# A change to a kernel

A Trainium2 kernel in raw Bass. Each change is traced through the code before it is run; then its result is given, and at the end why.

## The inputs

The reference program's inputs, by name, type and shape:

~~~text
x: float32 [2, 1024, 256]
ctx_1024: float32 [2, 77, 256]
mask_Bx1xSxS2_bk1: bool [2, 1, 1024, 77]
mask_Bx1xSxS2_ik1: int32 [2, 1, 1024, 77]
mask_BxSxS2_ik1: int32 [2, 1024, 77]
mask_BxS2_bf1: bool [2, 77]
L0_xattn_Wq: float32 [256, 256]
L0_xattn_bq: float32 [256]
L0_xattn_Wk: float32 [256, 256]
L0_xattn_bk: float32 [256]
L0_xattn_Wv: float32 [256, 256]
L0_xattn_bv: float32 [256]
L0_xattn_Wo: float32 [256, 256]
L0_xattn_bo: float32 [256]
L0_ffn_gate_w: float32 [8, 256]
L0_ffn_gate_b: float32 [8]
L0_ffn_expert_w: float32 [8, 256, 256]
L0_ffn_expert_b: float32 [8, 256]
L1_xattn_wq: float32 [256, 256]
L1_xattn_wk: float32 [256, 256]
L1_xattn_wv: float32 [256, 256]
L1_xattn_wo: float32 [256, 256]
L1_xattn_bo: float32 [256]
L1_ffn_rhs: float32 [256, 256]
L2_xattn_gamma: float32 [256]
L2_xattn_beta: float32 [256]
L2_ffn_gate_weight: float32 [8, 256]
L2_ffn_e_score_correction_bias: float32 [8]
L2_ffn_gate_proj: float32 [8, 128, 256]
L2_ffn_up_proj: float32 [8, 128, 256]
L2_ffn_down_proj: float32 [8, 256, 128]
L3_xattn_Wq: float32 [256, 1024]
L3_xattn_Wk: float32 [256, 256]
L3_xattn_Wv: float32 [256, 256]
L3_xattn_Wo: float32 [1024, 256]
L3_xattn_rel_pos_bias: float32 [16, 768]
L3_ffn_router_w: float32 [256, 8]
L3_ffn_router_b: float32 [8]
L3_ffn_w1: float32 [8, 256, 1024]
L3_ffn_b1: float32 [8, 1024]
L3_ffn_w2: float32 [8, 1024, 256]
L3_ffn_b2: float32 [8, 256]
L3_ffn_ow1: float32 [256, 1024]
L3_ffn_ob1: float32 [1024]
L3_ffn_ow2: float32 [1024, 256]
L3_ffn_ob2: float32 [256]
~~~

## The kernel

This version passes the check below. Parts that the changes do not touch are left out, as marked.

~~~python
import numpy as np
import concourse.bass as bass
from concourse import mybir
from contextlib import ExitStack
F32 = mybir.dt.float32
F32R = mybir.dt.float32r
BF16 = mybir.dt.bfloat16
I32 = mybir.dt.int32
U8 = mybir.dt.uint8
ALU = mybir.AluOpType
ACT = mybir.ActivationFunctionType
AX = mybir.AxisListType
P = 128
NT = 16
TB = 8
D = 256
CL = 77
HC = 8 * CL
QC = 4 * CL
# ... lines 20 to 22 left out
CAP = 320
OVER = 2048 - CAP
NS3 = 8 * CAP + OVER
# ... lines 26 to 28 left out
C_THR = 8
C_TRI = 16
C_END = 80
C_E320 = 264
C_KIND = 272
# ... lines 34 to 43 stand in the diff
                continue
# ... lines 45 to 77 stand in the diff
        self.q = [(i, []) for i in range(n)]
    def get(self):
        while not self.q:
            yield
        return self.q.pop(0)
    def free(self, i, *toks):
        self.q.append((i, list(toks)))
    def after(self, *toks):
        self.q = [(i, t + list(toks)) for i, t in self.q]
def bc(ap, dims):
    return bass.AP(tensor=ap.tensor, offset=ap.offset, ap=[list(ap.ap[0])] + [list(d) for d in dims])
def build_model(nc, I, out, last=8):
    ctx = ExitStack()
    with ctx:
        def sb(name, shape, dt=F32):
# ... lines 93 to 100 stand in the diff
        XNT = sb("XNT", [P, 2, 2, 512])
        QT = sb("QT", [P, 2, 2, 512])
        PB = sb("PB", [P, 3, 640])
        PT = sb("PT", [P, 2, 640])
        ATT = sb("ATT", [P, 2, D])
        OT = sb("OT", [P, 2, 2, 128])
        R1 = sb("R1", [P, 8600])
        R2 = sb("R2", [P, 6144])
        R3 = sb("R3", [P, 2560])
        R4 = sb("R4", [P, 2048])
        CT = sb("CT", [P, 2, 2, CL])
# ... lines 112 to 115 left out
        IDN = sb("IDN", [P, P])
# ... lines 117 to 122 left out
        YB = sb("YB", [P, 3, D])
        GA = sb("GA", [P, 4, D])
        HB = sb("HB", [P, 2, 2, 128])
        HT = sb("HT", [P, 2, 128])
        LG = sb("LG", [P, 2, 8, 8])
        RT = sb("RT", [P, 2, 12, 64])
        RV = sb("RV", [P, 2, 24, 8])
# ... lines 130 to 135 stand in the diff
        MX = sb("MX", [P, 4, 8])
        REC = sb("REC", [P, 4, 8])
        ONES = sb("ONES", [33, P], F32R)
        BR = sb("BR", [33, 2816], F32R)
        MKR = sb("MKR", [97, 4096], BF16)
        MK = MKR[0:CL, :].rearrange("p (l n) -> p l n", l=2)
        MROW = MKR[96:97, 0:2 * QC].rearrange("p (b n) -> p b n", b=2)
        ZROW = MKR[96:97, 1024:1160]
        SELB = sb("SELB", [CL, QC], BF16)
        UB = sb("UB", [P, P], BF16)
        OB = sb("OB", [P, P], BF16)
        MB = sb("MB", [P, 2, 84], BF16)
        RSQ = sb("RSQ", [P, 2, 256], BF16)
        RSC = sb("RSC", [P, 256])
        LSC = sb("LSC", [P, 2, 4, 4])
# ... lines 151 to 155 left out
        B1 = sb("B1", [P, 9, 8])
        xs_d = [nc.dram_tensor(f"xs{b}", [NJ * P, D], F32, kind="Internal").ap() for b in range(2)]
        ys_d = [nc.dram_tensor(f"ys{b}", [NJ * P, D], F32, kind="Internal").ap() for b in range(2)]
        xs3_d = nc.dram_tensor("xs3", [NS3, D], F32, kind="Internal").ap()
        ys3_d = nc.dram_tensor("ys3", [NS3, D], F32, kind="Internal").ap()
        def cst(col, dims, parts=P):
            return bc(CST[0:parts, col:col + 1], dims)
# ... lines 163 to 174 stand in the diff
                yield
            return T[key]
        tok = None
        for g in range(4):
            T["x", 0, g] = dma(SP, f"x{g}", X[:, 4 * g:4 * g + 4, :], I["x"][4 * g:4 * g + 4].rearrange("t p d -> p t d"))
            if g == 0:
                dma(SP, "cst", CST[:, :], I["cst"])
# ... lines 182 to 188 stand in the diff
        VX = [R1[:, 4096 + 2252 * l + 1232:4096 + 2252 * (l + 1)].rearrange("p (b h k n) -> p b h k n", b=2, h=2, k=5) for l in range(2)]
        WQ3 = R1[:, 0:2048].rearrange("p (k n) -> p k n", k=2)
        VWO = R1[:, 2048:7168].rearrange("p (b h k n) -> p b h k n", b=2, h=2, k=5)
        KBD = R1[:, 7168:8400].rearrange("p (b g n) -> p b g n", b=2, g=4)
        EW = R2[:, 0:4096].rearrange("p (k e n) -> p k e n", k=2, e=8)
        GU = R2[:, 0:4096].rearrange("p (k e n) -> p k e n", k=2, e=8)
        DN = R2[:, 4096:6144].rearrange("p (e n) -> p e n", e=8)
        VTF = R3[:, 0:2560].rearrange("p (o h n) -> p o h n", o=2, h=2)
        RB = R3[:, 0:2464].rearrange("p (s n) -> p s n", s=2)
        WO3 = R4[:, 0:2048].rearrange("p (r n) -> p r n", r=8)
        QRT = R4[:, 0:2048].rearrange("p (s n) -> p s n", s=4)
# ... lines 200 to 212 left out
        T["vec"] = dma(SP, "vec", RAW, I["bo01"])
# ... lines 214 to 217 left out
        dma(SP, "cst2", GB[:, 16:24], I["rb3"].partition_broadcast(P))
        dma(SP, "cst2", GBET[:, 0, :], I["gamma"].partition_broadcast(P))
        dma(SP, "cst2", GBET[:, 1, :], I["beta"].partition_broadcast(P))
        for k, n in enumerate(("gw0", "gw2", "rw3")):
            dma(SP, "cst2", GW[:, k], I[n].rearrange("(k p) e -> p k e", p=P))
# ... lines 223 to 229 stand in the diff
        rST, rMX, rREC = Ring(4), Ring(4), Ring(4)
        rXS, rXST, rYB, rHB, rHT = Ring(2), Ring(2), Ring(3), Ring(2), Ring(2)
# ... lines 232 to 238 stand in the diff
            PE.quiet(cost, f)
# ... lines 240 to 249 stand in the diff
            return DV.do(65 + n / 0.96, lambda e: e.tensor_scalar(o, a, s1, s2, op0=op0, op1=op1)) if op1 is not None else \
                DV.do(65 + n / 0.96, lambda e: e.tensor_scalar(o, a, s1, None, op0=op0))
        def stt(o, a, s, b_, op0, op1, n):
            return DV.do(65 + n / 0.96, lambda e: e.scalar_tensor_tensor(o, a, s, b_, op0=op0, op1=op1))
        def red(o, a, op, n, negate=False):
            return DV.do(65 + n / 0.96, lambda e: e.tensor_reduce(o, a, axis=AX.X, op=op, negate=negate))
        def vcopy(o, a, n):
            return DV.do(65 + n / 0.96, lambda e: e.tensor_copy(o, a))
        def recip(o, a, n):
            return DV.do(65 + 6.4 * n, lambda e: e.reciprocal(o, a))
# ... lines 260 to 263 left out
        def consts():
# ... lines 265 to 267 left out
            for k, (d, n) in enumerate(((xs_d[0], NJ * 2 * P), (xs_d[1], NJ * 2 * P), (xs3_d, NS3 * 2))):
                full = n // 2 // P * 2 * P
                T["zero", k] = dma(SP, f"z{k}", d[0:full // 2, :].rearrange("(p r) d -> p (r d)", p=P), bc(Z[:, 0:1], [[0, full // 2 // P], [1, 256]]))
                if full < n:
                    T["zero", k] = dma(SP, f"z{k}", d[full // 2:, :], Z[0:(n - full) // 2, 0:256])
            rXST.after(T["zero", 0], T["zero", 1], T["zero", 2])
            yield
            DV.wait(T["cst"])
            DV.do(100, lambda e: e.memset(PB[:, :, HC:640], 0.0))
            DV.do(100, lambda e: e.memset(CN[0:CL, :, D:D + 1], 1.0))
            DV.do(100, lambda e: e.memset(VAUG[0:CL, :, :, 16:17], 1.0))
            T["sel"] = vcopy(SELB[:, :], SELF[0:CL, 0:QC], QC)
            DV.do(100, lambda e: e.memset(ONE1[:, :], 1.0))
# ... lines 281 to 291 stand in the diff
            T["mk", 0] = ts(MK[:, 0, :], MKU, NEG, None, ALU.mult, None, 2048)
            rYB.after(T["mk", 0])
            h = vcopy(BR[0:1, 2304:2816], RAW, 512)
            DV.wait(h, o)
            T["br", 0] = tt(BR[32:33, 2304:2816], RAW.rearrange("p s d -> p (s d)"), BR[0:1, 2304:2816].bitcast(F32), ALU.subtract, 512)
            yield
            DV.wait(T["cst2"])
            T["cst2b"] = vcopy(UB[:, :], UB_F, P)
            rXS.after(T["cst2b"])
            T["cts"] = ts(CTS[:, :, :, :], CT[:, :, :, :], 1.0 / 16, None, ALU.mult, None, 308)
            yield
        def ln4(src, toks, dst, wfree):
            s, fr = yield from rST.get()
            DV.wait(fr, toks)
# ... lines 306 to 317 left out
            PO.wait(v1)
# ... lines 319 to 327 left out
            PO.wait(k, w)
            for _ in range(3):
                k = ptt(a_, y, y, ALU.mult, 4)
                PO.wait(k)
                k = ptt(b_, a_, h, ALU.mult, 4)
                PO.wait(k)
                k = pts(a_, b_, 1.5, 1.0, ALU.add, ALU.mult, 4)
                PO.wait(k)
                k = ptt(y, y, a_, ALU.mult, 4)
                PO.wait(k)
                yield
            PO.wait(wfree)
# ... lines 340 to 345 left out
        def xn_chunk(b, c, layer):
            t0 = 8 * b + 4 * c
            toks = []
# ... lines 349 to 356 left out
        def xn_turn(b, c, k):
            t0 = 8 * b + 4 * c
            s, fr = yield from rXNT.get()
            done, pt = [], []
            for i in range(2):
# ... lines 362 to 366 left out
                AC.wait(fr, p)
# ... lines 368 to 374 left out
        def kv01(l, b):
            yield from need("sel")
            w = WA[l]
            for h in range(2):
                g, gf = yield from gen.get()
                PE.wait(gf, T["cst"], (yield from need(f"w{l}", 0)))
                for k in range(2):
                    p = mm(bank(g, CL), w[:, 0, k, 128 * h:128 * h + 128], CT[:, b, k, :], k == 0, k == 1, CL, mark=k == 1)
                kt = KT[:, b, :]
                DV.wait(p, T.get(("kt", b)), T["vec"])
                if l == 0:
                    a = ts(kt, bank(g, CL), KB[:, h:h + 1], None, ALU.add, None, CL)
                else:
                    a = vcopy(kt, bank(g, CL), CL)
                gen.free(g, a)
                DV.wait(a, T["cst"])
                a = tt(KX[l][:, b, h, :].rearrange("p (j c) -> p j c", j=4), bc(kt, [[0, 4], [1, CL]]), cst(C_KIND, [[1, 4], [0, CL]]), ALU.mult, QC)
                T["kt", b] = a
# ... lines 393 to 399 stand in the diff
                p = mm(bank(g, D, CL), ONE1[0:1, 0:CL], BVR, False, True, D, mark=True)
            AC.wait(p, T.get(("va", b)), T["sel"])
            a = act(VAUG[0:CL, b, :, 0:16], bank(g, D, CL).rearrange("p (h d) -> p h d", h=16), ACT.Copy, D)
            gen.free(g, a)
            yield
# ... lines 405 to 421 left out
        def lnq01(l, b, c):
# ... lines 423 to 425 left out
            q, fr = yield from rQT.get()
            w = WA[l]
            a = []
            for h in range(2):
# ... lines 430 to 433 left out
                AC.wait(p, fr)
                if l == 0:
                    AC.wait(T["vec"])
# ... lines 437 to 444 left out
        def softmax(sl, mask):
            m, fr = yield from rMX.get()
            src = ps[:, 2 * sl:2 * sl + 2, 0:QC].rearrange("p j (h c) -> p j h c", c=CL)
            DV.wait(mask, fr)
            a = red(MX[:, m, :].rearrange("p (j h) -> p j h", j=2), src, ALU.max, HC)
            yield
            e, ef = yield from rPB.get()
            DV.wait(a, ef)
            a = tt(PB[:, e, 0:HC].rearrange("p (j h c) -> p j h c", j=2, c=CL), src, bc(MX[:, m, 0:1], [[4, 2], [1, 4], [0, CL]]), ALU.subtract, HC)
            rMX.free(m, a)
            sco.free(sl, a)
            yield
            AC.wait(a)
            a = act(PB[:, e, 0:HC], PB[:, e, 0:HC], ACT.Exp, HC)
            yield
            return e, a
        def turn(e, tok):
            u, uf = yield from rPT.get()
            g, gf = yield from gen.get()
            PE.wait(gf, tok)
            for j in range(4):
                p = tr(bank(g, 128, off=128 * j), PB[:, e, 128 * j:128 * j + 128], mark=j == 3)
            AC.wait(uf, p)
            a1 = act(PT[:, u, 0:512], bank(g), ACT.Copy, 512)
# ... lines 469 to 474 left out
            DV.wait(uf, p)
# ... lines 476 to 479 left out
        def att01(l, t, h):
# ... lines 481 to 490 left out
            sl, sf = yield from sco.get()
# ... lines 492 to 499 left out
            e, tok = yield from softmax(sl, p)
            u, toks = yield from turn(e, tok)
            vx = yield from need("vx", l, b, h)
            g, gf = yield from gen.get()
            PE.wait(gf, toks, vx, T["cst2b"])
# ... lines 505 to 510 left out
            r, rf = yield from rREC.get()
            o17 = bank(g, 136).rearrange("p (h d) -> p h d", h=8)
            DV.wait(p, rf)
# ... lines 514 to 520 left out
        def tail01(l, t):
            a0 = yield from need("atth", l, t, 0)
            a1 = yield from need("atth", l, t, 1)
            o = T["att", l, t]
            u, uf = yield from rOT.get()
            g, gf = yield from gen.get()
            PE.wait(gf, a0, a1)
# ... lines 528 to 530 left out
            AC.wait(p, uf)
# ... lines 532 to 548 left out
        def first_max(v, oh, tmp, m, n, idx, tok, g=8):
            DV.wait(tok)
# ... lines 551 to 570 left out
        def logits(b, layer, wi, bias):
            outs = []
            for c in range(2):
# ... lines 574 to 584 left out
                src = bank(g, 32).rearrange("p (t e) -> p t e", e=8)
# ... lines 586 to 593 left out
        def dispatch(b, layer, oh1, oh2, tok):
            DV.wait(tok, T.get(("mbfree", b)))
# ... lines 596 to 637 left out
            sl = vcopy(SLOT[:, b, :, :], sf, 16)
# ... lines 639 to 645 left out
            T["eid", layer, b] = ts(EID[0:1, b, 0:NJ], EIDF[0:1, b, 0:NJ], 7.0, None, ALU.min, None, NJ)
            yield
            PO.wait(sl, T["zero", b], T.get(("xsfree", b)), T["xn", layer, b, 0], T["xn", layer, b, 1])
            sc = []
            for t in range(8):
                for k in range(2):
                    sc = scatter(b, xs_d[b], XN[:, 8 * b + t, :], SLOT[:, b, k, t:t + 1])
                yield
            T["xs", layer, b] = sc
            for c in range(2):
                xfree[b, c] = xfree[b, c] + [sc]
# ... lines 657 to 674 stand in the diff
            rv = lambda k: RV[:, b, k, :]
            a = yield from first_max(l8, r8(b, 0), r8(b, 8), rv(0), 8, C_IDX, lg)
            DV.wait(a)
            a = stt(r8(b, 2), r8(b, 0), -1e30, l8, ALU.mult, ALU.add, 64)
# ... lines 679 to 682 left out
            AC.wait(d)
            e = act(rv(5), rv(4), ACT.Exp, 8)
# ... lines 685 to 693 left out
        def route2(b):
# ... lines 695 to 697 left out
            AC.wait(lg)
# ... lines 699 to 750 left out
        def expert(layer, b, j):
# ... lines 752 to 760 left out
            u, uf = yield from rXST.get()
# ... lines 762 to 766 left out
            AC.wait(p, uf)
# ... lines 768 to 770 left out
            y, yf = yield from rYB.get()
            if layer == 5:
                hb, hf = yield from rHB.get()
                ht, tf = yield from rHT.get()
# ... lines 775 to 786 left out
            else:
# ... lines 788 to 796 left out
                AC.wait(p, hf)
# ... lines 798 to 810 left out
                AC.wait(p, tf)
# ... lines 812 to 823 left out
            if j % 2:
                AC.wait(p, yf)
                a = act(YB[:, y, :], bank(g, D), ACT.Copy, D)
            else:
                DV.wait(p, yf)
# ... lines 829 to 843 left out
        def combine(layer, b, t):
            gt = yield from need("gate", layer, b)
            ys = yield from need("ys", layer, b)
# ... lines 847 to 850 left out
            PO.wait(sf, ys)
# ... lines 852 to 867 left out
        def rhs_quant():
            raw = XS3R
            d = dma(SP, "rhs", raw, I["rhsT"].rearrange("(k p) n -> p k n", p=P))
            am, sc, rs = (LSC[:, 1, k, 0:2] for k in range(3))
# ... lines 872 to 886 left out
            for k in range(2):
                g, gf = yield from gen.get()
                PE.wait(gf, a, T["cst"])
                for h in range(2):
                    p = tr(bank(g, 128, off=128 * h), raw[:, h, 128 * k:128 * k + 128], mark=h == 1)
                AC.wait(p)
# ... lines 893 to 904 left out
            AC.wait(p)
# ... lines 906 to 912 left out
        def quant(b, c):
# ... lines 914 to 916 left out
            am, sc, rs = (LSC2[:, b, c, 4 * j:4 * j + 4] for j in range(3))
# ... lines 918 to 940 left out
            for i in range(4):
                g, gf = yield from gen.get()
                u, uf = yield from rQTB.get()
# ... lines 944 to 947 left out
                AC.wait(p, uf)
# ... lines 949 to 957 left out
                y, yf = yield from rYB.get()
                DV.wait(p, yf, rq)
                v = stt(YB[:, y, :], bank(g, D), sc[:, i:i + 1], RSC[:, :], ALU.mult, ALU.mult, D)
                gen.free(g, v)
                DV.wait(v)
                yield
                v = tt(X[:, t0 + i, :], X[:, t0 + i, :], YB[:, y, :], ALU.add, D)
                rYB.free(y, v)
                T["x", 4, t0 + i] = v
                yield
            xfree[b, c] = pts_
        LSC2 = sb("LSC2", [P, 2, 2, 12])
        def att2(b, c):
            k = yield from xn_chunk(b, c, 4)
            s, done, pt = yield from xn_turn(b, c, k)
            t0 = 8 * b + 4 * c
            mk = yield from need("mk", 2)
            m, mf = yield from rMX.get()
            e, ef = yield from rPB.get()
            g, gf = yield from gen.get()
            PE.wait(gf, done, mk, T["sel"], T["cts"])
            for i in range(4):
                mm(bank(g, CL, off=CL * i), MK[:, 0, 128 * (t0 + i):128 * (t0 + i) + 128], SELB[:, 0:CL], True, False, CL, "b")
# ... lines 981 to 984 left out
            DV.wait(p, mf)
            a = red(MX[:, m, 0:4], bank(g, QC).rearrange("p (t c) -> p t c", c=CL), ALU.max, QC, negate=True)
            yield
            AC.wait(a, ef)
# ... lines 989 to 993 left out
            u, uf = yield from rPT.get()
# ... lines 995 to 999 left out
            AC.wait(p, uf)
# ... lines 1001 to 1004 left out
            r, rf = yield from rREC.get()
            for i in range(4):
# ... lines 1007 to 1009 left out
                DV.wait(p, rf, pt)
# ... lines 1011 to 1017 left out
            for i in range(4):
                PO.wait(T["x", 4, t0 + i], T["cst2"])
# ... lines 1020 to 1036 left out
        def prep3():
# ... lines 1038 to 1052 left out
            z1 = DV.do(1000, lambda e: e.memset(R1[:, 7168:8400], 0.0))
            z2 = DV.do(2000, lambda e: e.memset(R3[:, 0:2560], 0.0))
# ... lines 1055 to 1059 left out
            for b in range(2):
# ... lines 1061 to 1067 left out
                src = bank(g, D, CL).rearrange("p (h d) -> p h d", d=64)
# ... lines 1069 to 1086 left out
                AC.wait(p, z1)
# ... lines 1088 to 1105 left out
                DV.wait(p, z2, T.get("vtfree"))
# ... lines 1107 to 1113 left out
                for h in range(2):
                    for j in range(5):
# ... lines 1116 to 1120 left out
                        AC.wait(p, used)
# ... lines 1122 to 1138 left out
        def att3(t, h):
# ... lines 1140 to 1142 left out
            if h == 0:
                rb, rf = yield from rRB.get()
                SP.wait(rf, T["prep3"])
                T["rb", t] = (rb, dma(SP, f"rb{rb}", RB[:, rb, :], I["relb"][t % 8]))
            rb, rbt = yield from need("rb", t)
            u, uf = yield from rT1.get()
# ... lines 1149 to 1159 left out
            src = bank(g).rearrange("p (h d) -> p h d", d=64)
            DV.wait(p, uf)
# ... lines 1162 to 1166 left out
            PO.wait(a)
# ... lines 1168 to 1171 left out
            for j in range(4):
                p = tr(bank(g, 128, off=128 * j), QT[:, u, 0, 128 * j:128 * j + 128], mark=j == 3)
            rT1.free(u, p)
            AC.wait(p, wf)
            a = act(QRT[:, w, :], bank(g), ACT.Copy, 512)
            gen.free(g, a)
            yield
            sl, sf = yield from sco.get()
# ... lines 1180 to 1206 stand in the diff
            rREC.free(r, a)
            yield
            u, toks = yield from turn(e, a)
            g, gf = yield from gen.get()
            PE.wait(gf, toks, T["vwo", b])
            for j in range(5):
                p = mm(bank(g, D), PT[:, u, 128 * j:128 * j + 128], VWO[:, b, h, j, :], j == 0, j == 4, D, mark=j == 4)
            rPT.free(u, p)
            T["vwouse", t, h] = p
# ... lines 1216 to 1226 left out
        def route3(b):
# ... lines 1228 to 1236 left out
            mm(bank(g, 72), UB[:, :], MB[:, b, 0:72], True, False, 72, "b")
            for t in range(8):
                n = 8 - t
                p = mm(bank(g, 8 * n, off=8 * (t + 1)).rearrange("p (t e) -> p t e", e=8), OB[:, :], bc(MB[:, b, 8 * t:8 * t + 1], [[0, n], [1, 8]]), False, t == 7, 8 * n, "b", mark=t == 7)
            yield
            pos = r8(b, 1)
            DV.wait(p)
            if b == 0:
                T["tot"] = vcopy(RV[:, 0, 20, :], bank(g, 8, off=64), 8)
# ... lines 1246 to 1251 stand in the diff
            yield
            a = tt(r8(b, 2), r8(b, 0), pos, ALU.mult, 64)
            DV.wait(a)
            red(rv(0), r8(b, 2), ALU.add, 64)
            a = tt(r8(b, 3), r8(b, 0), cst(C_E320, [[0, 8], [1, 8]]), ALU.mult, 64)
            DV.wait(a)
            yield
            a = red(rv(1), r8(b, 3), ALU.add, 64)
# ... lines 1260 to 1266 left out
            mm(bank(g, 9), UB[:, :], MB[:, b, 72:81], True, False, 9, "b")
            for t in range(8):
                n = 8 - t
                p = mm(bank(g, n, off=t + 1), OB[:, :], bc(MB[:, b, 72 + t:73 + t], [[0, n]]), False, t == 7, n, "b", mark=t == 7)
            yield
            DV.wait(p, m)
            if b == 0:
                T["tot2"] = vcopy(RV[:, 0, 21, 0:1], bank(g, 1, off=8), 1)
# ... lines 1275 to 1280 stand in the diff
            yield
            a = stt(rv(5), rv(4), float(8 * CAP), rv(2), ALU.add, ALU.subtract, 8)
            DV.wait(a)
            a = tt(rv(6), rv(5), rv(3), ALU.mult, 8)
            DV.wait(a)
            a = tt(rv(7), rv(6), rv(2), ALU.add, 8)
            DV.wait(a)
            sl = vcopy(SLOT[:, b, 0, :], rv(7), 8)
            yield
            PO.wait(sl, T["zero", 2], T["xn", 7, b, 0], T["xn", 7, b, 1])
            for t in range(8):
                sc = scatter(b, xs3_d, XN[:, 8 * b + t, :], SLOT[:, b, 0, t:t + 1])
# ... lines 1293 to 1395 stand in the diff
                yield
            s, sf = yield from rGA.get()
            PO.wait(sf, ys)
            d = gather(f"ga{s}0", ys3_d, GA[:, 2 * s, :], SLOT[:, t // 8, 0, t % 8:t % 8 + 1])
            yield
# ... lines 1401 to 1474 left out
        def stream(b):
            out_ = []
            if last >= 1:
                out_ += [kv01(0, b)]
                for c in range(2):
                    out_.append(lnq01(0, b, c))
                for t in range(8 * b, 8 * b + 8):
                    out_ += [att01(0, t, 0), att01(0, t, 1), tail01(0, t)]
            if last >= 2:
                out_.append(route0(b))
                out_ += [expert(1, b, j) for j in range(NJ)]
                out_ += [combine(1, b, t) for t in range(8)]
            if last >= 3:
                out_.append(kv01(1, b))
                for c in range(2):
                    out_.append(lnq01(1, b, c))
                for t in range(8 * b, 8 * b + 8):
                    out_ += [att01(1, t, 0), att01(1, t, 1), tail01(1, t)]
            if last >= 4:
                out_ += [quant(b, 0), quant(b, 1)]
            if last >= 5:
                out_ += [att2(b, 0), att2(b, 1)]
            if last >= 6:
                out_.append(route2(b))
                out_ += [expert(5, b, j) for j in range(NJ)]
                out_ += [combine(5, b, t) for t in range(8)]
            if last >= 7:
                for c in range(2):
                    out_.append(ln3(b, c))
                    for t in range(8 * b + 4 * c, 8 * b + 4 * c + 4):
                        out_ += [att3(t, 0), att3(t, 1)]
            if last >= 8:
                out_.append(route3(b))
            return out_
        def joint():
            out_ = [consts(), loads()]
            if last >= 5:
                out_.append(loads2())
            if last >= 6:
                out_.append(loads3())
# ... lines 1515 to 1553 stand in the diff
                SP.play(e)
            @block.gpsimd
            def _(e):
                PO.play(e)
            @block.scalar
            def _(e):
                AC.play(e)
            @block.vector
            def _(e):
                DV.play(e)
            @block.tensor
            def _(e):
# ... lines 1566 to 1636 left out
    I = {k: nc.dram_tensor(f"in_{k}_dram", v.shape, mybir.dt.from_np(v.dtype), kind="ExternalInput").ap() for k, v in L.items()}
# ... lines 1638 to 1641 left out
~~~

## The check

Each version is built for the chip and then run in the instruction-level simulator with its race detector on. The run must end, and the outputs must be finite and agree with the reference within bounds. A version can fail by a data race, a semaphore race, a deadlock, NaN or inf, wrong values, a read of memory that it has not written, or a refusal by the build. The simulator fills memory that was never written with NaN and refuses most reads of bytes that still belong to an earlier tile.

## Change 1, to the kernel above

~~~diff
--- before.py
+++ after.py
@@ -34,10 +34,17 @@
 C_VIND = 276
 C_IDX4 = 531
 C_ALL = 535
+class Token:
+    __slots__ = ("sem", "v", "t")
+    def __init__(self):
+        self.sem, self.v, self.t = None, None, None
+class Steps:
+    def __init__(self):
+        self.ops, self.held = [], {}
 class Lane:
-    def __init__(self, sem, clock):
-        self.sem, self.n, self.prog, self.seen = sem, 0, [], {}
-        self.t, self.at, self.clock = 0.0, 0.0, clock
+    def __init__(self, sem, box):
+        self.sem, self.n, self.prog, self.seen, self.box = sem, 0, [], {}, box
+        self.t = 0.0
     def wait(self, *toks):
         for k in toks:
             if k is None:
@@ -45,33 +52,40 @@
             if isinstance(k, list):
                 self.wait(*k)
                 continue
-            sem, v, t = k
-            self.at = max(self.at, t)
-            if self.seen.get(sem, 0) < v:
-                self.seen[sem] = v
-                self.prog.append((0, sem, v))
-    def put(self, cost, fn, sem, inc):
-        start = max(self.t, self.at)
+            self.box.held.setdefault(self, []).append(k)
+    def put(self, cost, fn, counter=None, late=0.0):
+        tok = Token() if counter is not None else None
+        self.box.ops.append((self, self.box.held.pop(self, []), cost, fn, counter, tok, late))
+        return tok
+    def quiet(self, cost, fn):
+        self.put(cost, fn)
+    def own(self):
+        self.n += 1
+        return self.sem, self.n, 1
+    def do(self, cost, fn, late=120.0):
+        return self.put(cost, fn, self.own, late)
+    def commit(self, op):
+        _, waits, cost, fn, counter, tok, late = op
+        start = self.t
+        for k in waits:
+            start = max(start, k.t)
+            if self.seen.get(k.sem, 0) < k.v:
+                self.seen[k.sem] = k.v
+                self.prog.append((0, k.sem, k.v))
         self.t = start + cost
-        self.at = 0.0
-        self.prog.append((1, fn, sem, inc))
-        self.clock["emitted"] += 1
-        self.clock["last"] = self.t
-        return self.t
-    def quiet(self, cost, fn):
-        self.put(cost, fn, None, 0)
-    def do(self, cost, fn, late=120.0):
-        t = self.put(cost, fn, self.sem, 1)
-        self.n += 1
-        self.clock["last"] = t + late
-        return (self.sem, self.n, t + late)
+        if counter is None:
+            self.prog.append((1, fn, None, 0))
+        else:
+            tok.sem, tok.v, inc = counter()
+            tok.t = self.t + late
+            self.prog.append((1, fn, tok.sem, inc))
     def play(self, eng):
         for kind, a, *b in self.prog:
             if kind == 0:
                 eng.wait_ge(a, b[0])
             else:
                 i = a(eng)
-                if b[0] is not None:
+                if b[0] is not None and i is not None:
                     i.then_inc(b[0], b[1])
 class Ring:
     def __init__(self, n):
@@ -93,8 +107,8 @@
             return ctx.enter_context(nc.sbuf_tensor("s_" + name, shape, dt))
         def sem(name):
             return ctx.enter_context(nc.semaphore("q_" + name))
-        clock = {"emitted": 0, "last": 0.0}
-        PE, AC, DV, PO, SP = (Lane(sem(n), clock) for n in ("pe", "act", "dve", "pool", "sp"))
+        box = Steps()
+        PE, AC, DV, PO, SP = (Lane(sem(n), box) for n in ("pe", "act", "dve", "pool", "sp"))
         ps = ctx.enter_context(nc.psum_tensor("ps", [P, 8, 512], F32))
         X = sb("X", [P, NT, D])
         XN = sb("XN", [P, NT, D])
@@ -130,6 +144,7 @@
         SLOT = sb("SLOT", [P, 2, 2, 8], I32)
         EIDF = sb("EIDF", [P, 2, 24])
         EID = sb("EID", [P, 2, 24], I32)
+        CNT3 = sb("CNT3", [1, 12], I32)
         ST = sb("ST", [P, 4, 24])
         SM = sb("SM", [P, 4, 32])
         SMI = sb("SMI", [P, 4, 4], I32)
@@ -163,12 +178,18 @@
         T = {}
         counts = {}
         dsem = {}
-        def dma(lane, key, o, i, cost=650.0, late=2500.0, **kw):
+        def arrives(key):
             if key not in dsem:
                 dsem[key] = sem("d_" + key)
-            counts[key] = counts.get(key, 0) + 16
-            t = lane.put(cost, lambda e: e.dma_start(o, i, **kw), dsem[key], 16)
-            return (dsem[key], counts[key], t + late)
+            def counter():
+                counts[key] = counts.get(key, 0) + 16
+                return dsem[key], counts[key], 16
+            return counter
+        def dma(lane, key, o, i, cost=650.0, late=2000.0, **kw):
+            n = 1
+            for st, c in o.ap:
+                n *= c
+            return lane.put(cost, lambda e: e.dma_start(o, i, **kw), arrives(key), late + n * 4 / 330)
         def need(*key):
             key = key if len(key) > 1 else key[0]
             while key not in T:
@@ -182,7 +203,7 @@
                 dma(SP, "cst", IDN[:, :], I["idn"])
                 dma(SP, "cst", SELF[0:CL, :], I["sel"])
                 dma(SP, "cst", CT[:, 0, :, :], I["ctxT"][0].rearrange("(k p) c -> p k c", p=P))
-                dma(SP, "cst", CT[:, 1, :, :], I["ctxT"][1].rearrange("(k p) c -> p k c", p=P))
+                T["cst"] = dma(SP, "cst", CT[:, 1, :, :], I["ctxT"][1].rearrange("(k p) c -> p k c", p=P))
         W0 = R1[:, 0:2048].rearrange("p (w k n) -> p w k n", w=4, k=2)
         W1 = R1[:, 2048:4096].rearrange("p (w k n) -> p w k n", w=4, k=2)
         KX = [R1[:, 4096 + 2252 * l:4096 + 2252 * l + 1232].rearrange("p (b h n) -> p b h n", b=2, h=2) for l in range(2)]
@@ -223,7 +244,6 @@
         dma(SP, "cst2", B1[:, :, :], I["b1"])
         dma(SP, "cst2", CN[0:CL, 0, 0:D], I["ctx"][0])
         T["cst2"] = dma(SP, "cst2", CN[0:CL, 1, 0:D], I["ctx"][1])
-        T["cst"] = (dsem["cst"], counts["cst"], 6000.0)
         sco = Ring(2)
         gen = Ring(4)
         rXNT, rQT, rPB, rPT, rATT, rOT = Ring(2), Ring(2), Ring(3), Ring(2), Ring(2), Ring(2)
@@ -232,7 +252,7 @@
         def bank(g, cols=512, parts=P, off=0):
             return ps[0:parts, 4 + g, off:off + cols]
         def mm(o, l, r, start, stop, n, dt="f", mark=False, tp=None):
-            cost = {"f": max(4 * n / 2.4, 107.0), "r": max(n / 2.4, 107.0), "b": max(n / 2.4, 30.0)}[dt]
+            cost = {"f": max(4 * n / 2.4, 214.0), "r": max(n / 2.4, 107.0), "b": max(n / 2.4, 30.0)}[dt]
             f = lambda e: e.matmul(o, l, r, start=start, stop=stop)
             if mark:
                 return PE.do(cost, f, late=230.0)
@@ -240,10 +260,10 @@
         def tr(o, i, parts=P, mark=False):
             f = lambda e: e.transpose(o, i, IDN[0:parts, 0:parts])
             if mark:
-                return PE.do(56.0, f, late=230.0)
-            PE.quiet(56.0, f)
+                return PE.do(107.0, f, late=230.0)
+            PE.quiet(107.0, f)
         def act(o, i, fn, n, **kw):
-            return AC.do(60 + 93 * len(kw) + n / 1.2, lambda e: e.activation(o, i, fn, **kw))
+            return AC.do(60 + n / 1.2, lambda e: e.activation(o, i, fn, **kw))
         def tt(o, a, b_, op, n):
             return DV.do(65 + n / 0.96, lambda e: e.tensor_tensor(o, a, b_, op=op))
         def ts(o, a, s1, s2, op0, op1, n):
@@ -281,11 +301,11 @@
             DV.do(100, lambda e: e.memset(ZROW, 0.0))
             DV.do(100, lambda e: e.memset(MB[:, :, :], 0.0))
             DV.do(100, lambda e: e.memset(OB[:, :], 1.0))
-            DV.do(100, lambda e: e.memset(BR[:, :].bitcast(F32), 0.0))
+            T["zbr"] = DV.do(100, lambda e: e.memset(BR[:, :].bitcast(F32), 0.0))
             ONF = HB[0:33, 0, 0, :]
             o = DV.do(100, lambda e: e.memset(ONF, 1.0))
             DV.wait(o)
-            o = vcopy(ONES[:, :], ONF, P)
+            T["ones"] = o = vcopy(ONES[:, :], ONF, P)
             rHB.after(o)
             yield
             DV.wait(T["vec"])
@@ -393,7 +413,7 @@
                 T["kx", l, b, h] = a
                 yield
             g, gf = yield from gen.get()
-            PE.wait(gf, (yield from need(f"w{l}", 1)), T["vec"])
+            PE.wait(gf, (yield from need(f"w{l}", 1)), T["vec"], (yield from need("ones")))
             for k in range(2):
                 p = mm(bank(g, D, CL), CT[:, b, k, :], w[:, 1, k, :], k == 0, k == 1 and l == 1, D, mark=k == 1)
             if l == 0:
@@ -657,18 +677,9 @@
         def XST_E(b):
             return RT[0:1, b, 2:5, :].rearrange("p k n -> p (k n)")[:, 0:8 * NJ].rearrange("p (j e) -> p j e", e=8)
         def scatter(b, dst, src, idx):
-            key = f"sc{b}"
-            if key not in dsem:
-                dsem[key] = sem("d_" + key)
-            counts[key] = counts.get(key, 0) + 16
-            t = PO.put(1040, lambda e: e.indirect_dma_start(out=dst[:, :], out_offset=bass.IndirectOffsetOnAxis(ap=idx, axis=0), in_=src, in_offset=None), dsem[key], 16)
-            return (dsem[key], counts[key], t + 2500)
+            return PO.put(1040, lambda e: e.indirect_dma_start(out=dst[:, :], out_offset=bass.IndirectOffsetOnAxis(ap=idx, axis=0), in_=src, in_offset=None), arrives(f"sc{b}"), 2400)
         def gather(key, src, dst, idx):
-            if key not in dsem:
-                dsem[key] = sem("d_" + key)
-            counts[key] = counts.get(key, 0) + 16
-            t = PO.put(1040, lambda e: e.indirect_dma_start(out=dst, out_offset=None, in_=src[:, :], in_offset=bass.IndirectOffsetOnAxis(ap=idx, axis=0)), dsem[key], 16)
-            return (dsem[key], counts[key], t + 2500)
+            return PO.put(1040, lambda e: e.indirect_dma_start(out=dst, out_offset=None, in_=src[:, :], in_offset=bass.IndirectOffsetOnAxis(ap=idx, axis=0)), arrives(key), 2400)
         def route0(b):
             lg = yield from logits(b, 1, 0, 0)
             l8 = LG[:, b]
@@ -1180,27 +1191,33 @@
             PE.wait(sf, a, T["mrow"], rbt, T["kbd", b])
             for j in range(2):
                 o = ps[:, 2 * sl + j, 0:QC]
-                mm(o, OB[96:97, :], MROW[:, b, :], True, False, QC, "b")
                 for q in range(2):
                     pr = 2 * j + q
-                    mm(ps[:, 2 * sl + j, 154 * q:154 * q + 154], QRT[:, w, 128 * pr:128 * pr + 128], KBD[:, b, 2 * h + j, :], False, False, 154)
-                p = mm(o, IDN[:, :], RB[:, rb, HC * h + QC * j:HC * h + QC * j + QC], False, True, QC, mark=j == 1)
+                    mm(ps[:, 2 * sl + j, 154 * q:154 * q + 154], QRT[:, w, 128 * pr:128 * pr + 128], KBD[:, b, 2 * h + j, :], q == 0, False, 154)
+                p = mm(o, OB[96:97, :], MROW[:, b, :], False, True, QC, "b", mark=j == 1)
             rQRT.free(w, p)
-            T.setdefault(("rbuse", t), []).append(p)
+            yield
+            e, ef = yield from rPB.get()
+            m, mf = yield from rMX.get()
+            r, rf = yield from rREC.get()
+            p8 = PB[:, e, 0:HC].rearrange("p (h c) -> p h c", c=CL)
+            DV.wait(p, ef, rbt)
+            a = tt(PB[:, e, 0:HC].rearrange("p (j n) -> p j n", j=2), ps[:, 2 * sl:2 * sl + 2, 0:QC], RB[:, rb, HC * h:HC * h + HC].rearrange("p (j n) -> p j n", j=2), ALU.add, HC)
+            sco.free(sl, a)
+            T.setdefault(("rbuse", t), []).append(a)
             if len(T["rbuse", t]) == 2:
                 rRB.free(rb, *T["rbuse", t])
-            yield
-            e, tok = yield from softmax(sl, p)
-            r, rf = yield from rREC.get()
-            DV.wait(tok, rf)
-            p8 = PB[:, e, 0:HC].rearrange("p (h c) -> p h c", c=CL)
-            m, mf = yield from rMX.get()
-            DV.wait(mf)
-            a = red(MX[:, m, :], p8, ALU.add, HC)
-            DV.wait(a)
-            yield
-            a = recip(REC[:, r, :], MX[:, m, :], 8)
+            DV.wait(a, mf)
+            yield
+            a = red(MX[:, m, :], p8, ALU.max, HC, negate=True)
+            yield
+            AC.wait(a, rf)
+            for k in range(8):
+                a = AC.do(290, lambda e_, o=p8[:, k, :], m=MX[:, m, k:k + 1], s_=REC[:, r, k:k + 1]: e_.activation(o, o, ACT.Exp, bias=m, accum_out=s_))
             rMX.free(m, a)
+            yield
+            DV.wait(a)
+            a = recip(REC[:, r, :], REC[:, r, :], 8)
             DV.wait(a)
             yield
             a = tt(p8, p8, bc(REC[:, r, 0:1], [[1, 8], [0, CL]]), ALU.mult, HC)
@@ -1246,6 +1263,7 @@
                 a = vcopy(pos, bank(g, 64).rearrange("p (t e) -> p t e", e=8), 64)
             else:
                 DV.wait((yield from need("tot")))
+                tt(CNT3[0:1, 0:8], bank(g, 8, 1, off=64), RV[0:1, 0, 20, :], ALU.add, 8)
                 a = tt(pos, bank(g, 64).rearrange("p (t e) -> p t e", e=8), bc(RV[:, 0, 20, :], [[0, 8], [1, 8]]), ALU.add, 64)
             gen.free(g, a)
             DV.wait(a)
@@ -1275,6 +1293,7 @@
                 a = vcopy(rv(4), bank(g, 8), 8)
             else:
                 DV.wait((yield from need("tot2")))
+                T["cnt3"] = ts(CNT3[0:1, 8:9], bank(g, 1, 1, off=8), RV[0:1, 0, 21, 0:1], None, ALU.add, None, 1)
                 a = ts(rv(4), bank(g, 8), RV[:, 0, 21, 0:1], None, ALU.add, None, 8)
             gen.free(g, a)
             DV.wait(a)
@@ -1293,103 +1312,122 @@
                 yield
             T["xs3", b] = sc
             T["mbfree", b] = p
-        XS3 = QT[:, :, :, :].rearrange("p a b n -> p (a b n)")[:, 0:2048].rearrange("p (s t d) -> p s t d", s=2, t=4)
-        XT3 = [XNT[:, s, :, :] for s in range(2)]
-        HT3 = [R1[:, 4096 * s:4096 * s + 4096].rearrange("p (m n) -> p m n", m=8) for s in range(2)]
-        FW = [R2[:, 0:4096], XN[:, :, :].rearrange("p t d -> p (t d)")]
-        FWD = []
-        rXS3, rXT3, rHT3 = Ring(2), Ring(2), Ring(2)
+        XS3 = QT[:, :, :, :].rearrange("p a b n -> p (a b n)").rearrange("p (s d) -> p s d", d=D)
+        XT3 = XNT[:, :, :, :].rearrange("p a b n -> p (a b n)").rearrange("p (s k n) -> p s k n", k=2, n=P)
+        HT3 = [r[:, 1024 * k:1024 * k + 1024].rearrange("p (m n) -> p m n", m=8) for r in (R3, R4) for k in range(2)]
+        FW = [R2[:, 0:4096], R1[:, 0:4096], R1[:, 4096:8192], XN[:, :, :].rearrange("p t d -> p (t d)")]
+        rXS3, rXT3, rHT3, wide = Ring(6), Ring(6), Ring(4), Ring(4)
+        chunks3 = []
+        for e in range(8):
+            chunks3 += [(e, c, CAP * e + c, min(128, CAP - c)) for c in range(0, CAP, 128)]
+            chunks3 += [(8, c, 8 * CAP + c, min(128, OVER - c)) for c in (256 * e, 256 * e + 128) if c < OVER]
+        done3 = {}
         def weights3(e):
             if e == 0:
-                toks = []
+                fr = []
                 for b in range(2):
-                    toks.append((yield from need("guuse", b)))
-                fr = toks
-            elif e == 1:
+                    fr.append((yield from need("guuse", b)))
+            elif e == 8:
                 fr = [(yield from need("xs3", 0)), (yield from need("xs3", 1))]
+            elif e < 3:
+                fr = []
+                for t in range(NT):
+                    for h in range(2):
+                        fr.append((yield from need("vwouse", t, h)))
             else:
-                while len(FWD) < e - 1:
-                    yield
-                fr = FWD[e - 2]
-            s = e % 2
+                fr = yield from need("done3", e - 3)
+            s = 3 if e == 8 else e % 3
             SP.wait(fr)
             w1 = FW[s][:, 0:2048].rearrange("p (k n) -> p k n", k=2)
             w2 = FW[s][:, 2048:4096].rearrange("p (m n) -> p m n", m=8)
             dma(SP, f"fw{s}", w1, (I["w1"][e] if e < 8 else I["ow1"]).rearrange("(k p) n -> p k n", p=P))
-            T["fw", e] = (s, dma(SP, f"fw{s}", w2, (I["w2"][e] if e < 8 else I["ow2"]).rearrange("(m p) n -> p m n", p=P)))
-            yield
-        def ffn3(e, r0, n, final):
+            T["fw", e] = (w1, w2, dma(SP, f"fw{s}", w2, (I["w2"][e] if e < 8 else I["ow2"]).rearrange("(m p) n -> p m n", p=P)))
+            yield
+        creg = {}
+        def counts3():
+            k = yield from need("cnt3")
+            for t in range(NT):
+                for h in range(2):
+                    wide.after((yield from need("vwouse", t, h)))
+                    rHT3.after(T["vwouse", t, h])
+            PE.wait(k)
+            def load(e):
+                for i in range(9):
+                    creg["n", i] = e.alloc_register(f"n{i}")
+                    last = e.reg_load(creg["n", i], CNT3[0:1, i:i + 1])
+                for c in range(0, OVER, 128):
+                    creg["c", c] = e.alloc_register(f"c{c}")
+                    e.reg_mov(creg["c", c], c)
+                return last
+            T["creg"] = PE.do(4000, load)
+            yield
+        def when(x, c, cost, *fns):
+            def both(e):
+                with e.If_lt(creg["c", c], creg["n", x]):
+                    for f in fns:
+                        i = f(e)
+                    i.then_inc(PE.sem, 1)
+                with e.Else():
+                    e.sem_inc(PE.sem, 1)
+            return PE.put(cost, both, PE.own, 230.0)
+        def ffn3(x, c, r0, n):
             for b in range(2):
                 yield from need("xs3", b)
-            for t in range(NT):
-                yield from need("vwouse", t, 1)
+            yield from need("creg")
             yield from need("br", 3)
-            fs, fw = yield from need("fw", e)
-            w1 = FW[fs][:, 0:2048].rearrange("p (k n) -> p k n", k=2)
-            w2 = FW[fs][:, 2048:4096].rearrange("p (m n) -> p m n", m=8)
             s, sf = yield from rXS3.get()
-            full, rest = n // 128, n % 128
             SP.wait(sf, T["xs3", 0], T["xs3", 1], [T["x", 7, t] for t in range(NT)])
-            d = dma(SP, f"x3{s}", XS3[:, s, 0:full, :], xs3_d[r0:r0 + 128 * full, :].rearrange("(t p) d -> p t d", p=P))
-            if rest:
-                d = dma(SP, f"x3{s}", XS3[0:rest, s, full, :], xs3_d[r0 + 128 * full:r0 + n, :])
+            d = dma(SP, f"x3{s}", XS3[0:n, s, :], xs3_d[r0:r0 + n, :])
             yield
             u, uf = yield from rXT3.get()
-            nt = full + (rest > 0)
-            xt = []
-            for i in range(nt):
-                m = 128 if i < full else rest
-                g, gf = yield from gen.get()
-                PE.wait(gf, d)
-                for h in range(2):
-                    p = tr(bank(g, m, off=128 * h), XS3[0:m, s, i, 128 * h:128 * h + 128], parts=m, mark=h == 1)
-                DV.wait(p, uf)
-                a = vcopy(XT3[u][:, :, 128 * i:128 * i + m], bank(g, 256).rearrange("p (h n) -> p h n", h=2)[:, :, 0:m], 2 * m)
-                gen.free(g, a)
-                xt.append(a)
-                yield
+            g, gf = yield from gen.get()
+            PE.wait(gf, d, T["creg"])
+            p = when(x, c, 214, *[lambda e, h=h, g=g: e.transpose(bank(g, n, off=128 * h), XS3[0:n, s, 128 * h:128 * h + 128], IDN[0:n, 0:n]) for h in range(2)])
             rXS3.free(s, p)
+            DV.wait(p, uf)
+            xt = vcopy(XT3[:, u, :, 0:n], bank(g, 256).rearrange("p (h n) -> p h n", h=2)[:, :, 0:n], 2 * n)
+            gen.free(g, xt)
+            yield
+            w1, w2, fw = yield from need("fw", x)
             v, vf = yield from rHT3.get()
             ht = []
-            for m in range(8):
-                g, gf = yield from gen.get()
+            for q in range(2):
+                g, gf = yield from wide.get()
                 PE.wait(gf, xt, fw)
-                for k in range(2):
-                    p = mm(bank(g, n), w1[:, k, 128 * m:128 * m + 128], XT3[u][:, k, 0:n], k == 0, k == 1, n, mark=k == 1)
-                AC.wait(p, vf)
-                a = act(HT3[v][:, m, 0:n], bank(g, n), ACT.Relu, n, bias=B1[:, e, m:m + 1])
-                gen.free(g, a)
-                ht.append(a)
+                p = when(x, c, 8 * max(4 * n / 2.4, 214), *[lambda e, m=m, k=k, g=g: e.matmul(ps[:, g, 128 * m:128 * m + n], w1[:, k, 128 * (4 * q + m):128 * (4 * q + m) + 128], XT3[:, u, k, 0:n], start=k == 0, stop=k == 1) for m in range(4) for k in range(2)])
+                for m in range(4):
+                    o, i, bias = HT3[v][:, 4 * q + m, 0:n], ps[:, g, 128 * m:128 * m + n], B1[:, x, 4 * q + m:4 * q + m + 1]
+                    if m < 3:
+                        AC.wait(p, vf)
+                        a = act(o, i, ACT.Relu, 180, bias=bias)
+                    else:
+                        DV.wait(p, vf)
+                        a1 = ts(o, i, bias, 0.0, ALU.add, ALU.max, n)
+                wide.free(g, a, a1)
+                ht += [a, a1]
                 yield
             rXT3.free(u, p)
-            for i in range(nt):
-                q = 128 if i < full else rest
-                g, gf = yield from gen.get()
-                PE.wait(gf, ht)
-                for m in range(8):
-                    mm(bank(g, D, q), HT3[v][:, m, 128 * i:128 * i + q], w2[:, m, :], m == 0, False, D)
-                p = mm(bank(g, D, q), ONES[:, 0:q], BR[:, 256 * e:256 * e + 256], False, True, D, "r", mark=True)
-                yield
-                y, yf = yield from rYB.get()
-                DV.wait(p, yf)
-                a = vcopy(YB[0:q, y, :], bank(g, D, q), D)
-                gen.free(g, a)
-                yield
-                SP.wait(a)
-                d = dma(SP, f"yst{y}", ys3_d[r0 + 128 * i:r0 + 128 * i + q, :], YB[0:q, y, :])
-                rYB.free(y, d)
-                T.setdefault("ys3", []).append(d)
-                yield
+            g, gf = yield from gen.get()
+            PE.wait(gf, ht)
+            fns = [lambda e, m=m, g=g: e.matmul(bank(g, D, n), HT3[v][:, m, 0:n], w2[:, m, :], start=m == 0, stop=False) for m in range(8)]
+            fns.append(lambda e, g=g: e.matmul(bank(g, D, n), ONES[:, 0:n], BR[:, 256 * x:256 * x + 256], start=False, stop=True))
+            p = when(x, c, 8 * 427 + 107, *fns)
             rHT3.free(v, p)
-            if final:
-                FWD.append(p)
-        chunks3 = [(e, CAP * e, CAP, True) for e in range(8)]
-        r0 = 8 * CAP
-        while r0 < NS3:
-            n = min(512, NS3 - r0)
-            chunks3.append((8, r0, n, r0 + n == NS3))
-            r0 += n
-        NY3 = sum(-(-n // 128) for _, _, n, _ in chunks3)
+            done3.setdefault(x, []).append(p)
+            if len(done3[x]) == sum(k[0] == x for k in chunks3):
+                T["done3", x] = p
+            yield
+            y, yf = yield from rYB.get()
+            DV.wait(p, yf)
+            a = vcopy(YB[0:n, y, :], bank(g, D, n), D)
+            gen.free(g, a)
+            yield
+            SP.wait(a)
+            d = dma(SP, f"yst{y}", ys3_d[r0:r0 + n, :], YB[0:n, y, :])
+            rYB.free(y, d)
+            T.setdefault("ys3", []).append(d)
+            yield
+        NY3 = len(chunks3)
         def final3(t):
             ys = yield from need("ys3")
             while len(ys) < NY3:
@@ -1515,39 +1553,68 @@
             if last >= 7:
                 out_.append(prep3_after())
             if last >= 8:
-                out_ += [weights3(e) for e in range(9)]
+                out_ += [weights3(e) for e in (0, 1, 2, 8, 3, 4, 5, 6, 7)]
             return out_
         def ends():
             out_ = []
             if last >= 8:
-                out_ += [ffn3(*c) for c in chunks3]
+                out_ += [counts3()] + [ffn3(*c) for c in chunks3]
                 out_ += [final3(t) for t in range(NT)]
             return out_ + [store(t) for t in range(NT)]
-        streams = [(joint(), 3, 0.0), (stream(0), 5, 0.0), (stream(1), 5, 4000.0), (ends(), 3, 0.0)]
+        def take(ops):
+            for op in ops:
+                op[0].commit(op)
+        def begin(op):
+            t = op[0].t
+            for k in op[1]:
+                if k.v is None:
+                    return None
+                t = max(t, k.t)
+            return t
+        take(box.ops)
+        streams = [(joint(), 3, 1), (stream(0), 5, 0), (stream(1), 5, 2), (ends(), 5, 3)]
         active = []
         pend = [list(s[0]) for s in streams]
-        idle = 0
+        seq = 0
         while any(pend) or active:
-            for k, (_, w, bias) in enumerate(streams):
+            for k, (_, w, prio) in enumerate(streams):
                 while pend[k] and sum(a[1] == k for a in active) < w:
-                    active.append([bias, k, pend[k].pop(0)])
+                    active.append([(prio, seq), k, pend[k].pop(0), [], {}])
+                    seq += 1
+            active.sort(key=lambda a: a[0])
             moved = False
-            for a in sorted(active, key=lambda a: a[0]):
-                was = clock["emitted"]
+            for a in list(active):
+                if a[3]:
+                    continue
+                box.ops, box.held = [], a[4]
                 try:
                     next(a[2])
                 except StopIteration:
                     active.remove(a)
                     moved = True
-                if clock["emitted"] != was:
-                    a[0] = clock["last"]
-                    moved = True
-                if moved:
-                    break
-            idle = 0 if moved else idle + 1
-            if idle > 4:
+                a[3], a[4] = box.ops, box.held
+                if a[3] and a not in active:
+                    active.append(a)
+                    a[2] = iter(())
+            best = None
+            for a in active:
+                if not a[3]:
+                    continue
+                own = [op[5] for op in a[3]]
+                if any(k.v is None and k not in own for op in a[3] for k in op[1]):
+                    continue
+                t = begin(a[3][0])
+                if best is None or t < best[0]:
+                    best = (t, a)
+            if best is not None:
+                take(best[1][3])
+                best[1][3] = []
+            elif not moved:
                 raise RuntimeError("no task can go on: " + str(active))
-        SP.wait(T["out", NT - 1], [(dsem[k], v, 0.0) for k, v in counts.items() if k[0:2] in ("ys", "sc", "z0", "z1", "z2")])
+        for k, v in counts.items():
+            if k == "out" or k[0:2] in ("ys", "sc", "z0", "z1", "z2"):
+                SP.prog.append((0, dsem[k], v))
+        print("EST", [l.t for l in (PE, AC, DV, PO, SP)])
         with nc.Block() as block:
             @block.sync
             def _(e):
~~~

### Trace

1. Hunks in order.
 - `Token`/`Steps`/`Lane`: ops go into `box.ops`, waits into `box.held`; `commit` assigns semaphore values later. `play` calls the stored `fn` at the end.
 - `box` replaces `clock`; new `CNT3` [1,12] I32.
 - `dma`, `scatter`, `gather`: counters via `arrives`.
 - `T["cst"]` moves to the real last `cst` DMA; cost numbers change.
 - `T["zbr"]`, `T["ones"]` are named; `kv01` waits on `ones`.
 - `att3`: mask matmul last, RB added on DVE, Exp with `bias` and `accum_out`.
 - `route3`: counts into `CNT3`.
 - FFN: XS3 in QT, XT3 in XNT, HT3 in R3/R4, FW in R2/R1/XN; `counts3`, `when`, `ffn3` rewritten with banks 0 to 3 (`wide`) and 4 to 7 (`gen`).
 - Scheduler and final SP waits.

2. Lanes. Is a semaphore value ever used before it is set? An active block is committed only if `any(k.v is None and k not in own ...)` is false, and `commit` calls `counter()` in the same order as `self.prog.append`. Values and program order on a lane agree. The held waits survive a yield through `a[4]`. DMA counters for a key increase at commit too. This closes.

3. `cst`: is anything using `T["cst"]` before it exists? It is set in the `g == 0` pass, before any generator runs. Its semaphore count covers every earlier `cst` DMA, because it is the last one committed on that key. Closed.

4. `att3` PSUM. For j=0: q=0 has `start=True` on columns 0 to 153, q=1 has `start=False` on 154 to 307, then `OB`/`MROW` with `start=False` over 0 to 307. The Trainium skill's PSUM page says a first matmul clears the bits of the whole bank and a later one overwrites where the bit is clear. So q=1 overwrites, and the mask then adds on all 308 columns. Correct.

5. `att3` softmax. The DVE add reads one PSUM and one SBUF operand, which is allowed, and waits `p, ef, rbt`. `red` waits `a, mf`. The eight Exps wait `a, rf` and bind `o`, `m`, `s_` by default argument. `recip` waits for the last Exp, and ScalarE is strict FIFO. RB is released by the DVE token of both halves. `MX` holds the negated maximum used as bias, so exp(x - max) results. Columns 616 to 639 keep the memset zeros. No fault.

6. `CNT3`. For b=1, columns 64 to 71 of the bank hold the batch total (t=0 writes columns 8 to 71, t=7 writes 64 to 71), and `RV[:,0,20]` is batch 0's. The ninth entry uses column 8 and `tot2`. The `cnt3` token is the later DVE op, and `PE.wait(k)` precedes `load`. Registers for c = 0,128,...,1664 (14) plus nine counts. CAP chunks use c = 0,128,256, all present. A register budget is not shown.

7. Buffers. XS3: 2048 floats per partition give 8 slots of 256, ring of 6. XT3: the same. HT3: two of 1024 in R3 (2560) and two in R4 (2048). FW[1] and FW[2] cover R1[0:8192], over VWO and KBD; `weights3` for e of 1 or 2 takes all 32 `vwouse` tokens, and KBD reads precede those on PE. `wide.after` and `rHT3.after` take them as well. These fit.

8. `done3`: is the last appended `p` the last on PE? Appending happens when a generator runs, while commit goes by `begin` time. Chunk (x,256) could be committed before chunk (x,128) if both were pending. Then the next weight load could be released early. It needs an unusual ordering: equal times favour the earlier task, because `t < best[0]` is strict. Possible only.

9. `when`. The taken arm ends in `i.then_inc(PE.sem, 1)`; the other is `e.sem_inc(PE.sem, 1)`. Suppose chunk A's matmuls carry value 100 and are in flight, and chunk B is skipped with value 101. The PSUM page says a sequencer-only increment may fire before earlier engine work completes. A waiter on 100 could then be met by B's increment. Whether this builder's `If_lt` or `sem_inc` drains the engine is not shown. A possible semaphore race, not certain.

10. Skipped arms read old PSUM. Banks 0 to 3 previously carried 308 columns in the printed attention, and `wide` reads up to 512. Chunks (0,0) and (0,128), with n=128, fill all 512 columns of each bank they take when their counts are above 128. Later skips on those banks then see finite leftovers, and the results go to rows no SLOT names. Conditional at most.

11. Deferred closures in `ffn3`. The callables in `fns` run inside `both(e)`, reached from `play`, after all generators have ended. Which names are captured late? Transposes bind `h`, `g`; `s`, `n` are constant per call. The second layer binds `m`, `g`; `v`, `w2` are constant. The first layer is
 `lambda e, m=m, k=k, g=g: e.matmul(ps[:, g, 128 * m:128 * m + n], w1[:, k, 128 * (4 * q + m):...], ...)`
 inside `for q in range(2)`. Here `q` is not a default argument; it is the generator's own local. Does anything save it? The old `mm` received already sliced operands; this lambda slices when called. Nothing in `ffn3` reassigns `q` after the loop, so its final value is 1.

12. By hand for chunk (0,0), n=128. Pass q=0: bank 0, intended w1 columns 0 to 511. At play, m=0 gives 128*(4+0) = 512, m=3 gives 896. Pass q=1: bank 1, the same 512 to 1023. The bias and output, `HT3[v][:, 4 * q + m, 0:n]` and `B1[:, x, 4 * q + m:...]`, are built eagerly, so they use q=0 for the first half. HT3 blocks 0 to 3 therefore hold relu(w1 block m+4 times x plus bias block m), finite but wrong. The second layer multiplies them by w2 blocks 0 to 3. A middle chunk (3,128) and the last one do likewise. All slices stay in bounds (1024 at most), so nothing is refused.

13. Effect. Every executed chunk loses the first 512 of the 1024 hidden units of its expert and substitutes others. `final3` gathers `ys3_d` rows for every token, so every output row receives the wrong FFN result.

14. Weighing. The late `q` is certain on every schedule and gives finite, wrong outputs. The sequencer increment in `Else` and the order of `done3` are only possible, and would be reported before the comparison if the detector met them. The forecast is wrong values, with a semaphore race as the second candidate.

Verdict before the run: it gives wrong values (chance of passing: 3 in 100).

### Result

The version failed with a data race.

~~~text
PsumBankConflict: PSUM bank conflict (core 0): Activation READ(ps) and the earlier DVE READ(ps) both use PSUM bank 0, partitions 0-31, and nothing orders them: the earlier instruction is DVE instruction #1743 and engine Activation is only synchronized with DVE instructions through #1742.
Prior Instruction I-7585 : DVE TensorScalarPtr wait:S[q_pe]>=1008 out=[dt.float32@s_R3_set+384:[[2560, 128], [1, 128]]] in=[dt.float32@ps_set+384:[[4096, 128], [1, 128]], dt.float32@s_B1_set+3:[[72, 128], [1, 1]], 0] op0=AluOpType.add reverse0=False op1=AluOpType.max reverse1=False apply_transpose=False is_tensor_scalar_addr=False is_scalar_tensor_tensor=False is_tensor_tensor_scan=False negate_second_output=False  update:S[q_dve]++1
Current Instruction I-4232 : ACT Activation wait:S[q_pe]>=1008 out=[dt.float32@s_R3_set:[[2560, 128], [1, 128]]] in=[dt.float32@ps_set:[[4096, 128], [1, 128]], dt.float32@s_B1_set:[[72, 128], [1, 1]], 1, 0] func=ActivationFunctionType.Relu  update:S[q_act]++1
~~~

## Trying a fix

The message names two reads of PSUM bank 0: a DVE add/max into R3+384 from ps+384, and an Activation Relu into R3 from ps+0. Both wait for q_pe>=1008; Activation has seen DVE only through #1742, not #1743. In `ffn3`, chunk (0,0), q=0, one bank holds four blocks; `if m < 3:` sends three to ScalarE and block 3 (128*3=384) to VectorE, both behind one `p`. Disjoint columns do not help: the Trainium skill's PSUM page makes the hazard one of bank and quadrant. Every pass repeats it. A repair must keep one reader engine per bank; splitting by q does so and keeps both engines at work. Hidden behind it are the late `q` of steps 11 and 12 and the unordered `Else` increment of step 9, both mended.

~~~diff
--- before.py
+++ after.py
@@ -1369,6 +1369,8 @@
                     i.then_inc(PE.sem, 1)
                 with e.Else():
+                    e.wait_ge(PE.sem, tok.v - 1)
                     e.sem_inc(PE.sem, 1)
-            return PE.put(cost, both, PE.own, 230.0)
+            tok = PE.put(cost, both, PE.own, 230.0)
+            return tok
         def ffn3(x, c, r0, n):
             for b in range(2):
@@ -1395,15 +1397,15 @@
                 g, gf = yield from wide.get()
                 PE.wait(gf, xt, fw)
-                p = when(x, c, 8 * max(4 * n / 2.4, 214), *[lambda e, m=m, k=k, g=g: e.matmul(ps[:, g, 128 * m:128 * m + n], w1[:, k, 128 * (4 * q + m):128 * (4 * q + m) + 128], XT3[:, u, k, 0:n], start=k == 0, stop=k == 1) for m in range(4) for k in range(2)])
+                p = when(x, c, 8 * max(4 * n / 2.4, 214), *[lambda e, m=m, k=k, g=g, q=q: e.matmul(ps[:, g, 128 * m:128 * m + n], w1[:, k, 128 * (4 * q + m):128 * (4 * q + m) + 128], XT3[:, u, k, 0:n], start=k == 0, stop=k == 1) for m in range(4) for k in range(2)])
                 for m in range(4):
                     o, i, bias = HT3[v][:, 4 * q + m, 0:n], ps[:, g, 128 * m:128 * m + n], B1[:, x, 4 * q + m:4 * q + m + 1]
-                    if m < 3:
+                    if q == 0:
                         AC.wait(p, vf)
                         a = act(o, i, ACT.Relu, 180, bias=bias)
                     else:
                         DV.wait(p, vf)
-                        a1 = ts(o, i, bias, 0.0, ALU.add, ALU.max, n)
-                wide.free(g, a, a1)
-                ht += [a, a1]
+                        a = ts(o, i, bias, 0.0, ALU.add, ALU.max, n)
+                wide.free(g, a)
+                ht.append(a)
                 yield
             rXT3.free(u, p)
~~~

Each `wide` bank now has one reader: ScalarE for q=0, VectorE for q=1. Its last token frees the bank, and `ht` carries both tokens to the second layer. Binding `q` restores the w1 slices. The wait for `tok.v - 1` counts only earlier TensorE increments, all of which occur, so it adds no deadlock. Remaining risks are stale PSUM behind skipped chunks, the commit order behind `done3`, and numerical or race faults in parts not reached before. Chance of passing: 70 in 100.

The patched version passed the check.

The run confirms the patch as a whole, not each hunk, and nothing ran on a chip. It cures the collision and gives up both engines sharing one half. "A repair must keep one reader engine per bank" is too strict: a wait that orders the two readers would also remove the collision. "Each `wide` bank now has one reader" holds per fill only: `Ring(4)` can hand a bank to either half later. No run showed the `Else` race or tested its wait alone. `load` has a like place: `T["creg"]` increments on a `reg_load`, with no such wait.

## Why change 1 failed

The deciding rule is in the Trainium skill's PSUM page: two different engines that access one bank × 32-partition quadrant at the same time collide, reads against reads included, even at disjoint columns. A shared wait on the matmul orders both readers after the write, not against each other.

Before the change, `ffn3` took one bank for each of the eight blocks, and ScalarE alone read it. A chip would be harmed: that page measures `PSUM_COLLISION` and mostly wrong data for such readers when their reads overlap in time.

The trace in hindsight. Step 12 stood on the failing lines and passed them. It used `HT3[v][:, 4 * q + m, 0:n]` and the bias to follow block numbers, and never asked which engines read `ps[:, g, ...]`. Step 7 checked sizes and releases only.

Step 14 rightly said that a race is reported before the comparison. Its forecast of wrong values failed because this unordered bank pair was not among its candidates.

The late-bound `q` of steps 11 and 12 is a real second fault by the code, though the failing run stopped before showing it. The patched version has `q=q`. It also puts `e.wait_ge(PE.sem, tok.v - 1)` before the bare increment of step 9, so that increment follows all the earlier ones.

The patched version leaves the stale reads of step 10 and the append order of step 8 as they were. Its passing shows only that neither spoiled this run.

To carry over. When a change divides the evacuation of one PSUM bank between ScalarE and VectorE within the same 32-partition quadrant, check that a wait orders the two engines, since disjoint columns and a shared wait on the matmul do not prevent a collision.
